# A change to a kernel

A Trainium2 kernel in Tile. Each change is traced through the code before it is run; then its result is given, and at the end why.

## The inputs

From the reference program:

~~~python
kernel_name = 'mk_adj_preln_d2_adj_512_5e125e'
~~~

The reference program's inputs, by name, type and shape:

~~~text
x: float32 [128, 128, 512]
adj: float32 [128, 128, 128]
L0_gnn_W1: float32 [1024, 512]
L0_gnn_b1: float32 [1024]
L0_gnn_gamma: float32 [1024]
L0_gnn_beta: float32 [1024]
L0_gnn_W2: float32 [512, 1024]
L0_gnn_b2: float32 [512]
L1_gnn_W: float32 [512, 1024]
~~~

## The kernel

This version passes the check below.

~~~python
from contextlib import ExitStack
import concourse.bass as bass
import concourse.tile as tile
from concourse import mybir
from concourse._compat import with_exitstack
FP = mybir.dt.float32
AF = mybir.ActivationFunctionType
ALU = mybir.AluOpType
AX = mybir.AxisListType
PSUM = bass.MemoryType.PSUM
DRAM = bass.MemoryType.DRAM
EPS_LN = 1e-5
EPS_DEG = 1e-6
TINY = 1.1754943508222875e-38
@with_exitstack
def gnn_kernel(
    ctx: ExitStack,
    tc: tile.TileContext,
    x: bass.AP,
    adj: bass.AP,
    w1t: bass.AP,
    b1: bass.AP,
    gamma: bass.AP,
    beta: bass.AP,
    w2t: bass.AP,
    b2: bass.AP,
    wt: bass.AP,
    out: bass.AP,
):
    nc = tc.nc
    N, C, D = x.shape
    DH = w1t.shape[1]
    P = 128
    KD, KH = D // P, DH // P
    assert C == P and D == 512 and DH == 2 * D
    const = ctx.enter_context(tc.tile_pool(name="const", bufs=1))
    pool = ctx.enter_context(tc.tile_pool(name="pool", bufs=2))
    dram = ctx.enter_context(tc.tile_pool(name="dram", bufs=3, space=DRAM))
    psum = ctx.enter_context(tc.tile_pool(name="psum", bufs=7, space=PSUM))
    psmall = ctx.enter_context(tc.tile_pool(name="psmall", bufs=1, space=PSUM))
    def bank(name):
        return psum.tile([P, 512], FP, tag="ps", name=name)
    X, ADJ, ADJB = {}, {}, {}
    B = 32
    Q = P // B
    def load_blocks(dst, src):
        for j in range(Q):
            nc.sync.dma_start(
                out=dst[B * j : B * (j + 1), :].rearrange("b (i a) -> b i a", a=B),
                in_=src.rearrange("(i b) (j a) -> j b i a", b=B, a=B)[j],
            )
    def spread_blocks(dst, src, width, tag):
        K = width // P
        t = pool.tile([P, width], FP, tag=tag + "bt", name="bt")
        nc.vector.transpose(t, src)
        d = dram.tile([P, width], FP, tag=tag + "d", name="scratch")
        nc.sync.dma_start(out=d, in_=t)
        for jj in range(Q):
            for i in range(Q):
                nc.sync.dma_start(
                    out=dst[B * jj : B * (jj + 1), :, B * i : B * (i + 1)],
                    in_=d[B * i : B * (i + 1)].rearrange("a (j k b) -> j a k b", j=Q, k=K)[jj],
                )
    def load(b):
        X[b] = pool.tile([P, D], FP, tag="x", name="x_t", bufs=5)
        ADJ[b] = pool.tile([P, P], FP, tag="adj", name="adj_t", bufs=4)
        ADJB[b] = pool.tile([P, P], FP, tag="adjb", name="adjb", bufs=4)
        nc.sync.dma_start(out=ADJ[b], in_=adj[b])
        load_blocks(ADJB[b], adj[b])
        nc.sync.dma_start(out=X[b], in_=x[b])
    w1 = const.tile([P, KD, DH], FP, name="w1")
    w2 = const.tile([P, KH, D], FP, name="w2")
    w3 = const.tile([P, 2 * KD, D], FP, name="w3")
    b1_bc = const.tile([P, DH], FP, name="b1_bc")
    b2_bc = const.tile([P, D], FP, name="b2_bc")
    gb = const.tile([P, 2, KH], FP, name="gb")
    nc.scalar.dma_start(out=w1, in_=w1t.rearrange("(k p) h -> p k h", p=P))
    nc.scalar.dma_start(out=b1_bc, in_=b1.partition_broadcast(P))
    for jj in range(Q):
        part = slice(B * jj, B * (jj + 1))
        for i, v in enumerate((gamma, beta)):
            src = v.rearrange("(l a) (j h) -> j a h l", a=B, j=Q)[jj]
            for h in range(2):
                nc.gpsimd.dma_start(out=gb[part, i, 4 * h : 4 * h + 4], in_=src[:, h, :])
        nc.gpsimd.dma_start(out=w2[part], in_=w2t.rearrange("(j k a) o -> j a k o", j=Q, a=B)[jj])
    nc.gpsimd.dma_start(out=b2_bc, in_=b2.partition_broadcast(P))
    for jj in range(Q):
        nc.gpsimd.dma_start(out=w3[B * jj : B * (jj + 1), :KD, :],
                            in_=wt[:D].rearrange("(j k a) o -> j a k o", j=Q, a=B)[jj])
    nc.gpsimd.dma_start(out=w3[:, KD:, :], in_=wt[D:].rearrange("(k p) o -> p k o", p=P))
    eps = const.tile([P, 1], FP, name="eps")
    nc.vector.memset(eps, EPS_LN)
    betas = const.tile([P, KH, P], FP, name="betas")
    c0 = const.tile([P, D], FP, name="c0")
    def prepare_w2():
        nc.vector.tensor_copy(betas, gb[:, 1, :].unsqueeze(2).to_broadcast([P, KH, P]))
        pc = bank("pc")
        for k in range(KH):
            nc.tensor.matmul(pc, betas[:, k, :], w2[:, k, :], start=(k == 0), stop=(k == KH - 1))
        nc.vector.tensor_copy(c0, pc)
        for k in range(KH):
            nc.vector.tensor_scalar(w2[:, k, :], w2[:, k, :], gb[:, 0, k : k + 1], None, ALU.mult)
    def ln_stats(src, width, tag):
        st = pool.tile([P, width // 512, 6], FP, tag=tag + "st", name="st")
        for i in range(width // 512):
            nc.vector.bn_stats(st[:, i, :], src[:, i * 512 : (i + 1) * 512])
        mv = pool.tile([P, 2], FP, tag=tag + "mv", name="mv", bufs=3)
        nc.vector.bn_aggr(mv, st.rearrange("p i s -> p (i s)"))
        sd = pool.tile([P, 1], FP, tag=tag + "sd", name="sd", bufs=3)
        nc.scalar.activation(sd, mv[:, 1:2], AF.Sqrt, bias=eps)
        return mv, sd
    def ln_scale(mv, sd, tag):
        rs = pool.tile([P, 2], FP, tag=tag + "rs", name="rs", bufs=3)
        nc.vector.reciprocal(rs[:, 0:1], sd)
        nc.vector.scalar_tensor_tensor(rs[:, 1:2], mv[:, 0:1], -1.0, rs[:, 0:1], ALU.mult, ALU.mult)
        return rs
    def ln_relu(dst, src, mv, sd, tag):
        rs = ln_scale(mv, sd, tag)
        nc.scalar.activation(dst, src, AF.Relu, bias=rs[:, 1:2], scale=rs[:, 0:1])
    ST1, ST2, ST3 = {}, {}, {}
    HT, ANB, ANT, SB, S, DN = ({} for _ in range(6))
    H0, XB, Z1, R, NT, G, X1, H3, H3T, AGT = ({} for _ in range(10))
    def stats_and_incidence(b):
        ST1[b] = ln_stats(X[b], D, "l1")
        a = ADJ.pop(b)
        deg = pool.tile([P, 1], FP, tag="deg", name="deg")
        nc.vector.tensor_reduce(deg, a, AX.X, ALU.add)
        rdeg = pool.tile([P, 1], FP, tag="rdeg", name="rdeg")
        nc.vector.tensor_scalar(rdeg, deg, EPS_DEG, None, ALU.max)
        nc.vector.reciprocal(rdeg, rdeg)
        an = pool.tile([P, P], FP, tag="an", name="an")
        nc.vector.tensor_scalar(an, a, rdeg, None, ALU.mult)
        d = dram.tile([P, P], FP, tag="and", name="an_scratch")
        nc.sync.dma_start(out=d, in_=an)
        ANB[b] = pool.tile([P, P], FP, tag="anb", name="anb")
        load_blocks(ANB[b], d)
        at = pool.tile([P, P], FP, tag="adjt", name="adjt")
        nc.vector.transpose(at, ADJB.pop(b))
        HT[b] = pool.tile([P, P], FP, tag="ht", name="ht", bufs=3)
        cnt = pool.tile([P, 1], FP, tag="cnt", name="cnt")
        nc.vector.tensor_scalar(HT[b], at, 0.0, None, ALU.not_equal, ALU.add, accum_out=cnt)
        be = pool.tile([P, 1], FP, tag="be", name="be")
        nc.vector.tensor_scalar(be, cnt, 1.0, None, ALU.max)
        nc.vector.reciprocal(be, be)
        SB[b] = pool.tile([P, P + 1], FP, tag="sb", name="sb", bufs=3)
        nc.vector.tensor_scalar(SB[b][:, :P], HT[b], be, None, ALU.mult)
        nc.vector.tensor_copy(SB[b][:, P : P + 1], at[:, 0:1])
    def norm_and_transposes(b):
        H0[b] = pool.tile([P, D], FP, tag="h0", name="h0", bufs=4)
        ln_relu(H0[b], X[b], *ST1.pop(b), "l1")
        ANT[b] = pool.tile([P, P], FP, tag="ant", name="ant", bufs=13)
        nc.vector.transpose(ANT[b], ANB.pop(b))
        XB[b] = pool.tile([P, D], FP, tag="xb", name="xb", bufs=11)
        nc.gpsimd.tensor_tensor(XB[b], X.pop(b), H0[b], ALU.add)
    def node_matrix(b):
        ps = psmall.tile([P, P + 1], FP, tag="ps_s", name="ps_s")
        nc.tensor.matmul(ps, HT.pop(b), SB.pop(b), start=True, stop=True)
        S[b] = pool.tile([P, P], FP, tag="s", name="s", bufs=11)
        nc.scalar.activation(S[b], ps[:, :P], AF.Copy)
        dn = pool.tile([P, 1], FP, tag="dn", name="dn")
        nc.vector.tensor_copy(dn, ps[:, P : P + 1])
        inv = pool.tile([P, 1], FP, tag="inv", name="inv")
        nc.vector.tensor_scalar(inv, dn, TINY, None, ALU.max)
        nc.vector.reciprocal(inv, inv)
        DN[b] = pool.tile([P, 1], FP, tag="dinv", name="dinv", bufs=11)
        nc.vector.scalar_tensor_tensor(DN[b], dn, 0.0, inv, ALU.is_gt, ALU.mult)
    def conv1_nodes(b):
        pz = bank("pz1")
        h = H0.pop(b)
        for k in range(KD):
            nc.tensor.matmul(pz[:, k * P : (k + 1) * P], h[:, k * P : (k + 1) * P], S[b],
                             start=True, stop=True)
        Z1[b] = pool.tile([P, KD, P], FP, tag="z1", name="z1")
        nc.scalar.activation(Z1[b].rearrange("p k c -> p (k c)"), pz, AF.Copy)
    def conv1_weights(b):
        z = Z1.pop(b)
        R[b] = pool.tile([P, DH], FP, tag="r", name="r", bufs=4)
        for j in range(DH // 512):
            cols = slice(j * 512, (j + 1) * 512)
            po = bank("po1")
            for k in range(KD):
                nc.tensor.matmul(po, z[:, k, :], w1[:, k, cols], start=(k == 0), stop=(k == KD - 1))
            nc.vector.scalar_tensor_tensor(R[b][:, cols], po, DN[b], b1_bc[:, cols], ALU.mult, ALU.add)
        nc.scalar.activation(R[b], R[b], AF.Relu)
    def inner_stats(b):
        ST2[b] = ln_stats(R[b], DH, "l2")
    def inner_norm(b):
        mv, sd = ST2.pop(b)
        rs = pool.tile([P, 1], FP, tag="l2rs", name="l2rs")
        nc.vector.reciprocal(rs, sd)
        nc.vector.tensor_scalar(R[b], R[b], mv[:, 0:1], rs, ALU.subtract, ALU.mult)
    def inner_transposes(b):
        NT[b] = pool.tile([P, KH, P], FP, tag="nt", name="nt", bufs=3)
        spread_blocks(NT[b], R.pop(b), DH, "n")
    def conv2_weights(b):
        n = NT.pop(b)
        pg = bank("pg")
        for k in range(KH):
            nc.tensor.matmul(pg, n[:, k, :], w2[:, k, :], start=(k == 0), stop=(k == KH - 1))
        G[b] = pool.tile([P, D], FP, tag="g", name="g")
        nc.vector.tensor_tensor(G[b], pg, c0, ALU.add)
        nc.gpsimd.tensor_tensor(XB[b], XB[b], b2_bc, ALU.add)
    def conv2_nodes(b):
        py = bank("py")
        nc.tensor.matmul(py, S.pop(b), G.pop(b), start=True, stop=True)
        X1[b] = pool.tile([P, D], FP, tag="x1", name="x1", bufs=5)
        nc.vector.scalar_tensor_tensor(X1[b], py, DN.pop(b), XB.pop(b), ALU.mult, ALU.add)
        ST3[b] = ln_stats(X1[b], D, "l3")
    def norm_layer1(b):
        H3[b] = pool.tile([P, D], FP, tag="h3", name="h3", bufs=3)
        ln_relu(H3[b], X1[b], *ST3.pop(b), "l3")
        H3T[b] = pool.tile([P, KD, P], FP, tag="h3t", name="h3t", bufs=4)
        spread_blocks(H3T[b], H3[b], D, "h")
    def aggregate(b):
        h, an = H3.pop(b), ANT.pop(b)
        pa = bank("pag")
        for k in range(KD):
            nc.tensor.matmul(pa[:, k * P : (k + 1) * P], h[:, k * P : (k + 1) * P], an,
                             start=True, stop=True)
        AGT[b] = pool.tile([P, KD, P], FP, tag="agt", name="agt")
        nc.scalar.activation(AGT[b].rearrange("p k c -> p (k c)"), pa, AF.Copy)
    def finish(b):
        h, g = H3T.pop(b), AGT.pop(b)
        po = bank("po2")
        for k in range(2 * KD):
            lhs = h[:, k, :] if k < KD else g[:, k - KD, :]
            nc.tensor.matmul(po, lhs, w3[:, k, :], start=(k == 0), stop=(k == 2 * KD - 1))
        o = pool.tile([P, D], FP, tag="o", name="o", bufs=3)
        nc.vector.scalar_tensor_tensor(o, po, 0.0, X1.pop(b), ALU.max, ALU.add)
        nc.sync.dma_start(out=out[b], in_=o)
    ahead = 2
    stages = [
        (0, load),
        (ahead, stats_and_incidence),
        (ahead + 1, norm_and_transposes),
        (ahead + 2, node_matrix),
        (ahead + 3, conv1_nodes),
        (ahead + 4, conv1_weights),
        (ahead + 5, inner_stats),
        (ahead + 6, inner_norm),
        (ahead + 7, inner_transposes),
        (ahead + 9, conv2_weights),
        (ahead + 10, conv2_nodes),
        (ahead + 11, norm_layer1),
        (ahead + 12, aggregate),
        (ahead + 13, finish),
    ]
    for t in range(N + stages[-1][0]):
        if t == ahead + 5:
            prepare_w2()
        if t < N:
            load(t)
        for lag, stage in reversed(stages[1:]):
            if 0 <= t - lag < N:
                stage(t - lag)
_OUT = ((128, 128, 512), "float32")
def kernel(x, adj, L0_gnn_W1, L0_gnn_b1, L0_gnn_gamma, L0_gnn_beta, L0_gnn_W2, L0_gnn_b2, L1_gnn_W):
    import numpy as np
    import concourse.bacc as bacc
    from concourse.bass_utils import run_bass_kernel_spmd
    given = {
        "x": np.asarray(x),
        "adj": np.asarray(adj),
        "w1t": np.asarray(L0_gnn_W1).T,
        "b1": np.asarray(L0_gnn_b1),
        "gamma": np.asarray(L0_gnn_gamma).reshape(-1, 128).T,
        "beta": np.asarray(L0_gnn_beta).reshape(-1, 128).T,
        "w2t": np.asarray(L0_gnn_W2).T,
        "b2": np.asarray(L0_gnn_b2),
        "wt": np.asarray(L1_gnn_W).T,
    }
    nc = bacc.Bacc("TRN2", target_bir_lowering=False, num_devices=1)
    arrays, args = {}, []
    for name, a in given.items():
        a = np.ascontiguousarray(a)
        arrays[f"in_{name}_dram"] = a
        args.append(nc.dram_tensor(f"in_{name}_dram", a.shape, mybir.dt.from_np(a.dtype), kind="ExternalInput").ap())
    shape, dtype = _OUT
    args.append(nc.dram_tensor("out_dram", shape, mybir.dt.from_np(np.dtype(dtype)), kind="ExternalOutput").ap())
    with tile.TileContext(nc) as tc:
        gnn_kernel(tc, *args)
    r = run_bass_kernel_spmd(nc, [arrays], core_ids=[0])
    return r.results[0]["out_dram"]
~~~

## The check

Each version is built for the chip and then run in the instruction-level simulator with its race detector on. The run must end, and the outputs must be finite and agree with the reference within bounds. A version can fail by a data race, a semaphore race, a deadlock, NaN or inf, wrong values, a read of memory that it has not written, or a refusal by the build. The simulator fills memory that was never written with NaN and refuses most reads of bytes that still belong to an earlier tile. Tile gives a tile its slot at its first write; tiles of one tag take their slots in the order in which the code first writes them, while other ready work may be reordered; a deadlock over slots is found when the kernel is built.

## Change 1, to the kernel above

~~~diff
--- before.py
+++ after.py
@@ -31,228 +31,452 @@
     N, C, D = x.shape
     DH = w1t.shape[1]
     P = 128
+    B = 32
+    Q = P // B
     KD, KH = D // P, DH // P
-    assert C == P and D == 512 and DH == 2 * D
+    NP = N // 2
+    assert C == P and D == 512 and DH == 2 * D and N % 2 == 0
+    ADD, SUB, MUL, MAX = ALU.add, ALU.subtract, ALU.mult, ALU.max
     const = ctx.enter_context(tc.tile_pool(name="const", bufs=1))
     pool = ctx.enter_context(tc.tile_pool(name="pool", bufs=2))
     dram = ctx.enter_context(tc.tile_pool(name="dram", bufs=3, space=DRAM))
-    psum = ctx.enter_context(tc.tile_pool(name="psum", bufs=7, space=PSUM))
-    psmall = ctx.enter_context(tc.tile_pool(name="psmall", bufs=1, space=PSUM))
+    psum = ctx.enter_context(tc.tile_pool(name="psum", bufs=6, space=PSUM))
     def bank(name):
-        return psum.tile([P, 512], FP, tag="ps", name=name)
+        return psum.tile([P, 512], FP, tag="w", name=name)
+    def small_bank(name):
+        return psum.tile([P, 512], FP, tag="n", name=name, bufs=2)
     X, ADJ, ADJB = {}, {}, {}
-    B = 32
-    Q = P // B
     def load_blocks(dst, src):
         for j in range(Q):
             nc.sync.dma_start(
-                out=dst[B * j : B * (j + 1), :].rearrange("b (i a) -> b i a", a=B),
-                in_=src.rearrange("(i b) (j a) -> j b i a", b=B, a=B)[j],
+                out=dst[B * j : B * (j + 1)].rearrange("b g (i a) -> b g i a", a=B),
+                in_=src.rearrange("g (i b) (j a) -> j b g i a", b=B, a=B)[j],
             )
-    def spread_blocks(dst, src, width, tag):
-        K = width // P
-        t = pool.tile([P, width], FP, tag=tag + "bt", name="bt")
-        nc.vector.transpose(t, src)
-        d = dram.tile([P, width], FP, tag=tag + "d", name="scratch")
-        nc.sync.dma_start(out=d, in_=t)
-        for jj in range(Q):
-            for i in range(Q):
-                nc.sync.dma_start(
-                    out=dst[B * jj : B * (jj + 1), :, B * i : B * (i + 1)],
-                    in_=d[B * i : B * (i + 1)].rearrange("a (j k b) -> j a k b", j=Q, k=K)[jj],
-                )
-    def load(b):
-        X[b] = pool.tile([P, D], FP, tag="x", name="x_t", bufs=5)
-        ADJ[b] = pool.tile([P, P], FP, tag="adj", name="adj_t", bufs=4)
-        ADJB[b] = pool.tile([P, P], FP, tag="adjb", name="adjb", bufs=4)
-        nc.sync.dma_start(out=ADJ[b], in_=adj[b])
-        load_blocks(ADJB[b], adj[b])
-        nc.sync.dma_start(out=X[b], in_=x[b])
-    w1 = const.tile([P, KD, DH], FP, name="w1")
-    w2 = const.tile([P, KH, D], FP, name="w2")
-    w3 = const.tile([P, 2 * KD, D], FP, name="w3")
+    def load(p):
+        pair = slice(2 * p, 2 * p + 2)
+        ADJ[p] = pool.tile([P, 2, P], FP, tag="adj", name="adj_t", bufs=1)
+        ADJB[p] = pool.tile([P, 2, P], FP, tag="adjb", name="adjb", bufs=1)
+        X[p] = pool.tile([P, 2, D], FP, tag="x", name="x_t", bufs=4)
+        nc.sync.dma_start(out=ADJ[p], in_=adj[pair].rearrange("g c e -> c g e"))
+        load_blocks(ADJB[p], adj[pair])
+        nc.sync.dma_start(out=X[p], in_=x[pair].rearrange("g c d -> c g d"))
     b1_bc = const.tile([P, DH], FP, name="b1_bc")
     b2_bc = const.tile([P, D], FP, name="b2_bc")
     gb = const.tile([P, 2, KH], FP, name="gb")
-    nc.scalar.dma_start(out=w1, in_=w1t.rearrange("(k p) h -> p k h", p=P))
-    nc.scalar.dma_start(out=b1_bc, in_=b1.partition_broadcast(P))
-    for jj in range(Q):
-        part = slice(B * jj, B * (jj + 1))
-        for i, v in enumerate((gamma, beta)):
-            src = v.rearrange("(l a) (j h) -> j a h l", a=B, j=Q)[jj]
-            for h in range(2):
-                nc.gpsimd.dma_start(out=gb[part, i, 4 * h : 4 * h + 4], in_=src[:, h, :])
-        nc.gpsimd.dma_start(out=w2[part], in_=w2t.rearrange("(j k a) o -> j a k o", j=Q, a=B)[jj])
-    nc.gpsimd.dma_start(out=b2_bc, in_=b2.partition_broadcast(P))
-    for jj in range(Q):
-        nc.gpsimd.dma_start(out=w3[B * jj : B * (jj + 1), :KD, :],
-                            in_=wt[:D].rearrange("(j k a) o -> j a k o", j=Q, a=B)[jj])
-    nc.gpsimd.dma_start(out=w3[:, KD:, :], in_=wt[D:].rearrange("(k p) o -> p k o", p=P))
     eps = const.tile([P, 1], FP, name="eps")
     nc.vector.memset(eps, EPS_LN)
-    betas = const.tile([P, KH, P], FP, name="betas")
+    def operands(tag, k, n):
+        return {m: const.tile([P, k, n], FP, name=tag + m)
+                for m in ("b11", "b21", "b22", "t1", "t2", "t3", "t4")}
+    w1, w2, w3 = operands("w1", 2, 512), operands("w2", 4, 256), operands("w3", 2, 512)
+    BLOCKS = (("b11", 0, 0), ("t3", 0, 1), ("b22", 1, 1), ("b21", 1, 0))
+    def load_w1():
+        for m, rows, cols in BLOCKS:
+            nc.scalar.dma_start(
+                out=w1[m],
+                in_=w1t[256 * rows : 256 * rows + 256, 512 * cols : 512 * cols + 512]
+                .rearrange("(k p) h -> p k h", p=P))
+    def load_small():
+        nc.sync.dma_start(out=b1_bc, in_=b1.partition_broadcast(P))
+        for jj in range(Q):
+            for i, v in enumerate((gamma, beta)):
+                src = v.rearrange("(l a) (j h) -> j a h l", a=B, j=Q)[jj]
+                for h in range(2):
+                    nc.sync.dma_start(out=gb[B * jj : B * (jj + 1), i, 4 * h : 4 * h + 4],
+                                      in_=src[:, h, :])
+        nc.sync.dma_start(out=b2_bc, in_=b2.partition_broadcast(P))
+    def load_w2():
+        for jj in range(Q):
+            src = w2t.rearrange("(j k a) o -> j a k o", j=Q, a=B)[jj]
+            for m, rows, cols in BLOCKS:
+                nc.gpsimd.dma_start(
+                    out=w2[m][B * jj : B * (jj + 1)],
+                    in_=src[:, 4 * rows : 4 * rows + 4, 256 * cols : 256 * cols + 256])
+    def load_w3():
+        for jj in range(Q):
+            src = wt.rearrange("(n j k a) o -> j a n k o", n=2, j=Q, a=B)[jj]
+            for m, rows, cols in BLOCKS:
+                nc.gpsimd.dma_start(out=w3[m][B * jj : B * (jj + 1)],
+                                    in_=src[:, cols, 2 * rows : 2 * rows + 2, :])
+    def weight_sums(w, eng):
+        eng.tensor_tensor(w["t1"], w["t3"], w["b11"], SUB)
+        nc.gpsimd.tensor_tensor(w["t3"], w["b22"], w["t3"], SUB)
+        eng.tensor_tensor(w["t2"], w["b22"], w["t1"], SUB)
+        eng.tensor_tensor(w["t4"], w["b21"], w["t2"], SUB)
     c0 = const.tile([P, D], FP, name="c0")
     def prepare_w2():
-        nc.vector.tensor_copy(betas, gb[:, 1, :].unsqueeze(2).to_broadcast([P, KH, P]))
-        pc = bank("pc")
+        pc = small_bank("pc")
         for k in range(KH):
-            nc.tensor.matmul(pc, betas[:, k, :], w2[:, k, :], start=(k == 0), stop=(k == KH - 1))
+            betas = pool.tile([P, P], FP, tag="betas", name="betas")
+            nc.vector.tensor_copy(betas, gb[:, 1, k : k + 1].to_broadcast([P, P]))
+            for cols, ms in enumerate((("b11", "b21"), ("t3", "b22"))):
+                nc.tensor.matmul(pc[:, 256 * cols : 256 * cols + 256], betas,
+                                 w2[ms[k // 4]][:, k % 4, :], start=(k == 0 and cols == 0),
+                                 stop=(k == KH - 1), skip_group_check=True)
         nc.vector.tensor_copy(c0, pc)
-        for k in range(KH):
-            nc.vector.tensor_scalar(w2[:, k, :], w2[:, k, :], gb[:, 0, k : k + 1], None, ALU.mult)
-    def ln_stats(src, width, tag):
+        for m, rows in (("t3", 0), ("b11", 0), ("b22", 1), ("b21", 1)):
+            for k in range(4):
+                nc.scalar.activation(w2[m][:, k, :], w2[m][:, k, :], AF.Copy,
+                                     scale=gb[:, 0, 4 * rows + k : 4 * rows + k + 1])
+        weight_sums(w2, nc.vector)
+    def ln_stats(src, mv, tag):
+        width = src.shape[-1]
         st = pool.tile([P, width // 512, 6], FP, tag=tag + "st", name="st")
         for i in range(width // 512):
             nc.vector.bn_stats(st[:, i, :], src[:, i * 512 : (i + 1) * 512])
-        mv = pool.tile([P, 2], FP, tag=tag + "mv", name="mv", bufs=3)
         nc.vector.bn_aggr(mv, st.rearrange("p i s -> p (i s)"))
-        sd = pool.tile([P, 1], FP, tag=tag + "sd", name="sd", bufs=3)
-        nc.scalar.activation(sd, mv[:, 1:2], AF.Sqrt, bias=eps)
-        return mv, sd
-    def ln_scale(mv, sd, tag):
-        rs = pool.tile([P, 2], FP, tag=tag + "rs", name="rs", bufs=3)
-        nc.vector.reciprocal(rs[:, 0:1], sd)
-        nc.vector.scalar_tensor_tensor(rs[:, 1:2], mv[:, 0:1], -1.0, rs[:, 0:1], ALU.mult, ALU.mult)
+    def ln_scale(mv, tag):
+        sd = pool.tile([P, 2], FP, tag=tag + "sd", name="sd")
+        nc.scalar.activation(sd, mv[:, :, 1], AF.Sqrt, bias=eps)
+        rs = pool.tile([P, 2, 2], FP, tag=tag + "rs", name="rs")
+        nc.vector.reciprocal(rs[:, 0, :], sd)
+        nc.vector.scalar_tensor_tensor(rs[:, 1, :], mv[:, :, 0], -1.0, rs[:, 0, :], MUL, MUL)
         return rs
-    def ln_relu(dst, src, mv, sd, tag):
-        rs = ln_scale(mv, sd, tag)
-        nc.scalar.activation(dst, src, AF.Relu, bias=rs[:, 1:2], scale=rs[:, 0:1])
-    ST1, ST2, ST3 = {}, {}, {}
-    HT, ANB, ANT, SB, S, DN = ({} for _ in range(6))
-    H0, XB, Z1, R, NT, G, X1, H3, H3T, AGT = ({} for _ in range(10))
-    def stats_and_incidence(b):
-        ST1[b] = ln_stats(X[b], D, "l1")
-        a = ADJ.pop(b)
-        deg = pool.tile([P, 1], FP, tag="deg", name="deg")
-        nc.vector.tensor_reduce(deg, a, AX.X, ALU.add)
-        rdeg = pool.tile([P, 1], FP, tag="rdeg", name="rdeg")
-        nc.vector.tensor_scalar(rdeg, deg, EPS_DEG, None, ALU.max)
-        nc.vector.reciprocal(rdeg, rdeg)
-        an = pool.tile([P, P], FP, tag="an", name="an")
-        nc.vector.tensor_scalar(an, a, rdeg, None, ALU.mult)
-        d = dram.tile([P, P], FP, tag="and", name="an_scratch")
-        nc.sync.dma_start(out=d, in_=an)
-        ANB[b] = pool.tile([P, P], FP, tag="anb", name="anb")
-        load_blocks(ANB[b], d)
-        at = pool.tile([P, P], FP, tag="adjt", name="adjt")
-        nc.vector.transpose(at, ADJB.pop(b))
-        HT[b] = pool.tile([P, P], FP, tag="ht", name="ht", bufs=3)
-        cnt = pool.tile([P, 1], FP, tag="cnt", name="cnt")
-        nc.vector.tensor_scalar(HT[b], at, 0.0, None, ALU.not_equal, ALU.add, accum_out=cnt)
-        be = pool.tile([P, 1], FP, tag="be", name="be")
-        nc.vector.tensor_scalar(be, cnt, 1.0, None, ALU.max)
-        nc.vector.reciprocal(be, be)
-        SB[b] = pool.tile([P, P + 1], FP, tag="sb", name="sb", bufs=3)
-        nc.vector.tensor_scalar(SB[b][:, :P], HT[b], be, None, ALU.mult)
-        nc.vector.tensor_copy(SB[b][:, P : P + 1], at[:, 0:1])
-    def norm_and_transposes(b):
-        H0[b] = pool.tile([P, D], FP, tag="h0", name="h0", bufs=4)
-        ln_relu(H0[b], X[b], *ST1.pop(b), "l1")
-        ANT[b] = pool.tile([P, P], FP, tag="ant", name="ant", bufs=13)
-        nc.vector.transpose(ANT[b], ANB.pop(b))
-        XB[b] = pool.tile([P, D], FP, tag="xb", name="xb", bufs=11)
-        nc.gpsimd.tensor_tensor(XB[b], X.pop(b), H0[b], ALU.add)
-    def node_matrix(b):
-        ps = psmall.tile([P, P + 1], FP, tag="ps_s", name="ps_s")
-        nc.tensor.matmul(ps, HT.pop(b), SB.pop(b), start=True, stop=True)
-        S[b] = pool.tile([P, P], FP, tag="s", name="s", bufs=11)
-        nc.scalar.activation(S[b], ps[:, :P], AF.Copy)
-        dn = pool.tile([P, 1], FP, tag="dn", name="dn")
-        nc.vector.tensor_copy(dn, ps[:, P : P + 1])
-        inv = pool.tile([P, 1], FP, tag="inv", name="inv")
-        nc.vector.tensor_scalar(inv, dn, TINY, None, ALU.max)
+    def seven(w, left, kk, n, hooks, fill):
+        A, Bb, Cc = bank("pA"), bank("pB"), bank("pC")
+        A, Bb, Cc = A[:, :n], Bb[:, :n], Cc[:, :n]
+        def product(dst, lhs, rhs, first):
+            for k in range(kk):
+                nc.tensor.matmul(dst, left[lhs](k), w[rhs][:, k, :], start=(first and k == 0),
+                                 stop=(k == kk - 1), skip_group_check=True)
+        for name, dst, lhs, rhs, first in (
+            ("p1", A, "a11", "b11", True),
+            ("p2", Bb, "a12", "b21", True),
+            ("p6", A, "s2", "t2", False),
+            ("p5", Cc, "s1", "t1", True),
+            ("p7", A, "s3", "t3", False),
+            ("fill", None, None, None, None),
+            ("p4", A, "a22", "t4", False),
+            ("p3", Cc, "s4", "b22", False),
+        ):
+            if dst is None:
+                for f in fill:
+                    f()
+            else:
+                product(dst, lhs, rhs, first)
+            if hooks["bg"]:
+                for f in hooks["bg"].pop(0):
+                    f()
+            if name in hooks:
+                hooks[name](A, Bb, Cc)
+    MV, RS = {}, {}
+    HT, ANT, SB, S, DN = ({} for _ in range(5))
+    H0, L1, R, NT, L2, G, X1, H3, H3T, L3, GB, OP, PZ, PS = ({} for _ in range(14))
+    def stats(p, kind, g):
+        if (kind, p) not in MV:
+            MV[kind, p] = pool.tile([P, 2, 2], FP, tag=f"mv{kind}", name="mv")
+        src = R[p][g] if kind == 2 else (X if kind == 1 else X1)[p][:, g, :]
+        ln_stats(src, MV[kind, p][:, g, :], f"l{kind}")
+    def scales(p, kind):
+        RS[kind, p] = ln_scale(MV.pop((kind, p)), f"l{kind}")
+    def prep_adj(p):
+        a = ADJ.pop(p)
+        deg = pool.tile([P, 2], FP, tag="deg", name="deg")
+        nc.vector.tensor_reduce(deg, a, AX.X, ADD)
+        nc.vector.tensor_scalar(deg, deg, EPS_DEG, None, MAX)
+        nc.vector.reciprocal(deg, deg)
+        nc.vector.tensor_tensor(a, a, deg.unsqueeze(2).to_broadcast([P, 2, P]), MUL)
+        d = dram.tile([2, P, P], FP, tag="and", name="an_scratch")
+        nc.sync.dma_start(out=d.rearrange("g c e -> c g e"), in_=a)
+        anb = pool.tile([P, 2, P], FP, tag="anb", name="anb", bufs=1)
+        load_blocks(anb, d)
+        ANT[p] = anb
+    def prep_incidence(p, part):
+        if part == 0:
+            at = pool.tile([P, 2, P], FP, tag="ht", name="adjt", bufs=1)
+            nc.vector.transpose(at.rearrange("p g c -> p (g c)"),
+                                ADJB.pop(p).rearrange("p g c -> p (g c)"))
+            SB[p] = pool.tile([P, 2, P + 1], FP, tag="sb", name="sb", bufs=1)
+            nc.vector.tensor_copy(SB[p][:, :, P : P + 1], at[:, :, 0:1])
+            nc.vector.tensor_scalar(at, at, 0.0, None, ALU.not_equal)
+            HT[p] = at
+            return
+        cnt = pool.tile([P, 2], FP, tag="cnt", name="cnt")
+        nc.vector.tensor_reduce(cnt, HT[p], AX.X, ADD)
+        nc.vector.tensor_scalar(cnt, cnt, 1.0, None, MAX)
+        nc.vector.reciprocal(cnt, cnt)
+        nc.vector.tensor_tensor(SB[p][:, :, :P], HT[p], cnt.unsqueeze(2).to_broadcast([P, 2, P]), MUL)
+    def prep_norm(p, g):
+        rs = RS[1, p]
+        if g == 0:
+            H0[p] = pool.tile([P, 2, D], FP, tag="h0", name="h0", bufs=1)
+        nc.scalar.activation(H0[p][:, g, :], X[p][:, g, :], AF.Relu,
+                             bias=rs[:, 1, g : g + 1], scale=rs[:, 0, g : g + 1])
+    def residual(p, g):
+        nc.gpsimd.tensor_tensor(X[p][:, g, :], X[p][:, g, :], H0[p][:, g, :], ADD)
+        nc.gpsimd.tensor_tensor(X[p][:, g, :], X[p][:, g, :], b2_bc, ADD)
+    def prep_ant(p):
+        anb = ANT[p]
+        ANT[p] = pool.tile([P, 2, P], FP, tag="ant", name="ant", bufs=5)
+        nc.vector.transpose(ANT[p].rearrange("p g c -> p (g c)"), anb.rearrange("p g c -> p (g c)"))
+    def node_matrix(p):
+        ps = small_bank("ps_s")
+        sb, ht = SB.pop(p), HT.pop(p)
+        for g in range(2):
+            nc.tensor.matmul(ps[:, g * 256 : g * 256 + P + 1], ht[:, g, :], sb[:, g, :],
+                             start=True, stop=True)
+        v = ps.rearrange("p (g c) -> p g c", g=2)
+        S[p] = pool.tile([P, 2, P], FP, tag="s", name="s", bufs=3)
+        nc.scalar.activation(S[p], v[:, :, :P], AF.Copy)
+        inv = pool.tile([P, 2], FP, tag="inv", name="inv")
+        nc.vector.tensor_scalar(inv, v[:, :, P], TINY, None, MAX)
         nc.vector.reciprocal(inv, inv)
-        DN[b] = pool.tile([P, 1], FP, tag="dinv", name="dinv", bufs=11)
-        nc.vector.scalar_tensor_tensor(DN[b], dn, 0.0, inv, ALU.is_gt, ALU.mult)
-    def conv1_nodes(b):
-        pz = bank("pz1")
-        h = H0.pop(b)
-        for k in range(KD):
-            nc.tensor.matmul(pz[:, k * P : (k + 1) * P], h[:, k * P : (k + 1) * P], S[b],
-                             start=True, stop=True)
-        Z1[b] = pool.tile([P, KD, P], FP, tag="z1", name="z1")
-        nc.scalar.activation(Z1[b].rearrange("p k c -> p (k c)"), pz, AF.Copy)
-    def conv1_weights(b):
-        z = Z1.pop(b)
-        R[b] = pool.tile([P, DH], FP, tag="r", name="r", bufs=4)
-        for j in range(DH // 512):
-            cols = slice(j * 512, (j + 1) * 512)
-            po = bank("po1")
+        DN[p] = pool.tile([P, 2], FP, tag="dinv", name="dinv", bufs=4)
+        nc.vector.scalar_tensor_tensor(DN[p], v[:, :, P], 0.0, inv, ALU.is_gt, MUL)
+    def left_tiles(tag, names, k):
+        return {m: pool.tile([P, k, P], FP, tag=tag + m, name=tag + m, bufs=1) for m in names}
+    def chunked(tiles):
+        return {m: (lambda k, t=t: t[:, k, :]) for m, t in tiles.items()}
+    def conv1_nodes(p):
+        h = H0[p]
+        pz = []
+        for g in range(2):
+            z = small_bank("pz")
             for k in range(KD):
-                nc.tensor.matmul(po, z[:, k, :], w1[:, k, cols], start=(k == 0), stop=(k == KD - 1))
-            nc.vector.scalar_tensor_tensor(R[b][:, cols], po, DN[b], b1_bc[:, cols], ALU.mult, ALU.add)
-        nc.scalar.activation(R[b], R[b], AF.Relu)
-    def inner_stats(b):
-        ST2[b] = ln_stats(R[b], DH, "l2")
-    def inner_norm(b):
-        mv, sd = ST2.pop(b)
-        rs = pool.tile([P, 1], FP, tag="l2rs", name="l2rs")
-        nc.vector.reciprocal(rs, sd)
-        nc.vector.tensor_scalar(R[b], R[b], mv[:, 0:1], rs, ALU.subtract, ALU.mult)
-    def inner_transposes(b):
-        NT[b] = pool.tile([P, KH, P], FP, tag="nt", name="nt", bufs=3)
-        spread_blocks(NT[b], R.pop(b), DH, "n")
-    def conv2_weights(b):
-        n = NT.pop(b)
-        pg = bank("pg")
-        for k in range(KH):
-            nc.tensor.matmul(pg, n[:, k, :], w2[:, k, :], start=(k == 0), stop=(k == KH - 1))
-        G[b] = pool.tile([P, D], FP, tag="g", name="g")
-        nc.vector.tensor_tensor(G[b], pg, c0, ALU.add)
-        nc.gpsimd.tensor_tensor(XB[b], XB[b], b2_bc, ALU.add)
-    def conv2_nodes(b):
-        py = bank("py")
-        nc.tensor.matmul(py, S.pop(b), G.pop(b), start=True, stop=True)
-        X1[b] = pool.tile([P, D], FP, tag="x1", name="x1", bufs=5)
-        nc.vector.scalar_tensor_tensor(X1[b], py, DN.pop(b), XB.pop(b), ALU.mult, ALU.add)
-        ST3[b] = ln_stats(X1[b], D, "l3")
-    def norm_layer1(b):
-        H3[b] = pool.tile([P, D], FP, tag="h3", name="h3", bufs=3)
-        ln_relu(H3[b], X1[b], *ST3.pop(b), "l3")
-        H3T[b] = pool.tile([P, KD, P], FP, tag="h3t", name="h3t", bufs=4)
-        spread_blocks(H3T[b], H3[b], D, "h")
-    def aggregate(b):
-        h, an = H3.pop(b), ANT.pop(b)
-        pa = bank("pag")
-        for k in range(KD):
-            nc.tensor.matmul(pa[:, k * P : (k + 1) * P], h[:, k * P : (k + 1) * P], an,
-                             start=True, stop=True)
-        AGT[b] = pool.tile([P, KD, P], FP, tag="agt", name="agt")
-        nc.scalar.activation(AGT[b].rearrange("p k c -> p (k c)"), pa, AF.Copy)
-    def finish(b):
-        h, g = H3T.pop(b), AGT.pop(b)
-        po = bank("po2")
-        for k in range(2 * KD):
-            lhs = h[:, k, :] if k < KD else g[:, k - KD, :]
-            nc.tensor.matmul(po, lhs, w3[:, k, :], start=(k == 0), stop=(k == 2 * KD - 1))
-        o = pool.tile([P, D], FP, tag="o", name="o", bufs=3)
-        nc.vector.scalar_tensor_tensor(o, po, 0.0, X1.pop(b), ALU.max, ALU.add)
-        nc.sync.dma_start(out=out[b], in_=o)
-    ahead = 2
-    stages = [
-        (0, load),
-        (ahead, stats_and_incidence),
-        (ahead + 1, norm_and_transposes),
-        (ahead + 2, node_matrix),
-        (ahead + 3, conv1_nodes),
-        (ahead + 4, conv1_weights),
-        (ahead + 5, inner_stats),
-        (ahead + 6, inner_norm),
-        (ahead + 7, inner_transposes),
-        (ahead + 9, conv2_weights),
-        (ahead + 10, conv2_nodes),
-        (ahead + 11, norm_layer1),
-        (ahead + 12, aggregate),
-        (ahead + 13, finish),
-    ]
-    for t in range(N + stages[-1][0]):
-        if t == ahead + 5:
-            prepare_w2()
-        if t < N:
-            load(t)
-        for lag, stage in reversed(stages[1:]):
-            if 0 <= t - lag < N:
-                stage(t - lag)
+                nc.tensor.matmul(z[:, k * P : (k + 1) * P], h[:, g, k * P : (k + 1) * P],
+                                 S[p][:, g, :], start=True, stop=True)
+            pz.append(z.rearrange("p (k c) -> p k c", k=KD))
+        PZ[p] = pz
+    def conv1_left(p):
+        pz = PZ.pop(p)
+        l = left_tiles("z", ("a11", "a12", "a22", "s1", "s2", "s3", "s4"), 2)
+        nc.scalar.activation(l["a11"], pz[0][:, :2], AF.Copy)
+        nc.scalar.activation(l["a22"], pz[1][:, 2:], AF.Copy)
+        nc.scalar.activation(l["a12"], pz[0][:, 2:], AF.Copy)
+        nc.vector.tensor_tensor(l["s1"], pz[1][:, :2], l["a22"], ADD)
+        nc.vector.tensor_tensor(l["s3"], l["a11"], pz[1][:, :2], SUB)
+        nc.gpsimd.tensor_tensor(l["s2"], l["s1"], l["a11"], SUB)
+        nc.gpsimd.tensor_tensor(l["s4"], l["a12"], l["s2"], SUB)
+        L1[p] = chunked(l)
+    def conv1_weights(p, bg, fill):
+        dn = DN[p]
+        ra, rb = (pool.tile([P, DH], FP, tag="r", name="r", bufs=4) for _ in range(2))
+        R[p] = [ra, rb]
+        lo, hi = slice(0, 512), slice(512, 1024)
+        da, db = dn[:, 0:1], dn[:, 1:2]
+        stt = nc.vector.scalar_tensor_tensor
+        def p7(A, Bb, Cc):
+            nc.scalar.activation(rb[:, hi], A, AF.Copy, scale=db)
+            stt(rb[:, hi], Cc, db, rb[:, hi], MUL, ADD)
+            nc.gpsimd.tensor_tensor(rb[:, hi], rb[:, hi], b1_bc[:, hi], ADD)
+        def p3(A, Bb, Cc):
+            stt(ra[:, hi], Cc, da, ra[:, hi], MUL, ADD)
+            for h in (lo, hi):
+                nc.gpsimd.tensor_tensor(ra[:, h], ra[:, h], b1_bc[:, h], ADD)
+        seven(w1, L1.pop(p), 2, 512, {
+            "bg": bg,
+            "p1": lambda A, Bb, Cc: nc.scalar.activation(ra[:, lo], A, AF.Copy, scale=da),
+            "p2": lambda A, Bb, Cc: stt(ra[:, lo], Bb, da, ra[:, lo], MUL, ADD),
+            "p6": lambda A, Bb, Cc: nc.scalar.activation(ra[:, hi], A, AF.Copy, scale=da),
+            "p7": p7,
+            "p4": lambda A, Bb, Cc: stt(rb[:, lo], A, db, b1_bc[:, lo], MUL, ADD),
+            "p3": p3,
+        }, fill)
+    def inner_relu(p, g):
+        nc.scalar.activation(R[p][g], R[p][g], AF.Relu)
+    def inner_norm(p, g):
+        rs = RS[2, p]
+        nc.scalar.activation(R[p][g], R[p][g], AF.Identity, bias=rs[:, 1, g : g + 1],
+                             scale=rs[:, 0, g : g + 1])
+    def inner_transpose(p, g):
+        t = pool.tile([P, Q, B, KH], FP, tag="r", name="bt", bufs=4)
+        nc.vector.transpose(t.rearrange("p j b k -> p j k b"),
+                            R[p][g].rearrange("p (j k b) -> p j k b", j=Q, k=KH))
+        d = dram.tile([P, DH], FP, tag="nd", name="n_scratch")
+        nc.sync.dma_start(out=d, in_=t.rearrange("p j b k -> p (j b k)"))
+        nt = pool.tile([P, P, KH], FP, tag="r", name="nt", bufs=4)
+        for jj in range(Q):
+            nc.sync.dma_start(
+                out=nt[B * jj : B * (jj + 1)].rearrange("a (i b) k -> a i (b k)", b=B),
+                in_=d.rearrange("(i a) (j e) -> j a i e", a=B, j=Q)[jj])
+        NT[p, g] = nt
+    def conv2_left(p, *names):
+        if p not in L2:
+            L2[p] = {m: pool.tile([P, 4, P], FP, tag="n" + m, name="n" + m, bufs=1)
+                     for m in ("a11", "a12", "a22", "s1", "s2", "s3", "s4")}
+        l = L2[p]
+        na, nb = (NT[p, g].rearrange("p c k -> p k c") if (p, g) in NT else None for g in range(2))
+        tt, copy = nc.vector.tensor_tensor, nc.scalar.activation
+        for m in names:
+            if m == "a11":
+                copy(l[m], na[:, :4], AF.Copy)
+            elif m == "a12":
+                copy(l[m], na[:, 4:], AF.Copy)
+            elif m == "a22":
+                copy(l[m], nb[:, 4:], AF.Copy)
+            elif m == "s1":
+                tt(l[m], nb[:, :4], nb[:, 4:], ADD)
+            elif m == "s2":
+                tt(l[m], l["s1"], l["a11"], SUB)
+            elif m == "s3":
+                tt(l[m], na[:, :4], nb[:, :4], SUB)
+            elif m == "s4":
+                nc.gpsimd.tensor_tensor(l[m], l["a12"], l["s2"], SUB)
+    def conv2_weights(p, bg, fill):
+        G[p] = g = pool.tile([P, 2, D], FP, tag="g", name="g", bufs=1)
+        lo, hi = slice(0, 256), slice(256, 512)
+        tt, copy = nc.vector.tensor_tensor, nc.scalar.activation
+        def p7(A, Bb, Cc):
+            copy(g[:, 1, hi], A, AF.Copy)
+            tt(g[:, 1, hi], Cc, g[:, 1, hi], ADD)
+            nc.gpsimd.tensor_tensor(g[:, 1, hi], g[:, 1, hi], c0[:, hi], ADD)
+        def p3(A, Bb, Cc):
+            tt(g[:, 0, hi], Cc, g[:, 0, hi], ADD)
+            nc.gpsimd.tensor_tensor(g[:, 0, :], g[:, 0, :], c0, ADD)
+        seven(w2, chunked(L2.pop(p)), 4, 256, {
+            "bg": bg,
+            "p1": lambda A, Bb, Cc: copy(g[:, 0, lo], A, AF.Copy),
+            "p2": lambda A, Bb, Cc: tt(g[:, 0, lo], Bb, g[:, 0, lo], ADD),
+            "p6": lambda A, Bb, Cc: copy(g[:, 0, hi], A, AF.Copy),
+            "p7": p7,
+            "p4": lambda A, Bb, Cc: tt(g[:, 1, lo], A, c0[:, lo], ADD),
+            "p3": p3,
+        }, fill)
+    def conv2_nodes(p):
+        g, s = G.pop(p), S.pop(p)
+        for i in (1, 0):
+            py = small_bank("py")
+            nc.tensor.matmul(py, s[:, i, :], g[:, i, :], start=True, stop=True)
+            PS[p, i] = py
+    def conv2_out(p, g):
+        if p not in X1:
+            X1[p] = pool.tile([P, 2, D], FP, tag="x1", name="x1", bufs=3)
+        nc.vector.scalar_tensor_tensor(X1[p][:, g, :], PS.pop((p, g)), DN[p][:, g : g + 1],
+                                       X[p][:, g, :], MUL, ADD)
+    def layer1_norm(p, g):
+        rs = RS[3, p]
+        if p not in H3:
+            H3[p] = pool.tile([P, 2, D], FP, tag="h3", name="h3", bufs=1)
+        nc.scalar.activation(H3[p][:, g, :], X1[p][:, g, :], AF.Relu,
+                             bias=rs[:, 1, g : g + 1], scale=rs[:, 0, g : g + 1])
+    def layer1_transpose(p, g):
+        t = pool.tile([P, Q, B, KD], FP, tag="hbt", name="hbt")
+        nc.vector.transpose(t.rearrange("p j b k -> p j k b"),
+                            H3[p][:, g, :].rearrange("p (j k b) -> p j k b", j=Q, k=KD))
+        d = dram.tile([P, D], FP, tag="hd", name="h_scratch")
+        nc.sync.dma_start(out=d, in_=t.rearrange("p j b k -> p (j b k)"))
+        if p not in H3T:
+            H3T[p] = pool.tile([P, 2, P, KD], FP, tag="h3t", name="h3t")
+        for jj in range(Q):
+            nc.sync.dma_start(
+                out=H3T[p][B * jj : B * (jj + 1), g].rearrange("a (i b) k -> a i (b k)", b=B),
+                in_=d.rearrange("(i a) (j e) -> j a i e", a=B, j=Q)[jj])
+    def layer1_left(p):
+        t = H3T.pop(p)
+        na, nb = (t[:, g].rearrange("p c k -> p k c") for g in range(2))
+        l = left_tiles("h", ("s1", "s2", "s3", "s4"), 2)
+        nc.vector.tensor_tensor(l["s1"], nb[:, :2], nb[:, 2:], ADD)
+        nc.vector.tensor_tensor(l["s3"], na[:, :2], nb[:, :2], SUB)
+        nc.gpsimd.tensor_tensor(l["s2"], l["s1"], na[:, :2], SUB)
+        nc.gpsimd.tensor_tensor(l["s4"], na[:, 2:], l["s2"], SUB)
+        L3[p] = chunked(l) | {
+            "a11": lambda k: t[:, 0, :, k],
+            "a12": lambda k: t[:, 0, :, 2 + k],
+            "a22": lambda k: t[:, 1, :, 2 + k],
+        }
+    def layer1_weights(p, bg, fill):
+        GB[p] = gb_t = pool.tile([P, 2, D], FP, tag="gb", name="gb_t", bufs=1)
+        o = pool.tile([P, D], FP, tag="oa", name="oa", bufs=1)
+        tt, copy = nc.vector.tensor_tensor, nc.scalar.activation
+        def p7(A, Bb, Cc):
+            copy(gb_t[:, 1, :], A, AF.Copy)
+            tt(gb_t[:, 1, :], Cc, gb_t[:, 1, :], ADD)
+        def p3(A, Bb, Cc):
+            tt(gb_t[:, 0, :], Cc, gb_t[:, 0, :], ADD)
+            OP[p] = A, Bb, o
+        seven(w3, L3.pop(p), 2, 512, {
+            "bg": bg,
+            "p1": lambda A, Bb, Cc: copy(o, A, AF.Copy),
+            "p6": lambda A, Bb, Cc: copy(gb_t[:, 0, :], A, AF.Copy),
+            "p7": p7,
+            "p3": p3,
+        }, fill)
+    def aggregate(p):
+        A, Bb, o = OP[p]
+        g, an = GB.pop(p), ANT.pop(p)
+        nc.tensor.matmul(A, an[:, 1, :], g[:, 1, :], start=False, stop=True, skip_group_check=True)
+        nc.tensor.matmul(Bb, an[:, 0, :], g[:, 0, :], start=False, stop=True, skip_group_check=True)
+    def finish(p):
+        A, Bb, o = OP.pop(p)
+        x1 = X1[p]
+        nc.vector.scalar_tensor_tensor(x1[:, 1, :], A, 0.0, x1[:, 1, :], MAX, ADD)
+        nc.vector.tensor_tensor(o, Bb, o, ADD)
+        nc.vector.scalar_tensor_tensor(x1[:, 0, :], o, 0.0, x1[:, 0, :], MAX, ADD)
+        nc.sync.dma_start(out=out[2 * p : 2 * p + 2].rearrange("g c d -> c g d"), in_=x1)
+    def at(p, f, *a):
+        return [lambda: f(p, *a)] if 0 <= p < NP else []
+    def run(stage, p, bg, fill):
+        if 0 <= p < NP:
+            stage(p, bg, fill)
+            return
+        for i, fs in enumerate(bg):
+            for f in (fill if i == 5 else []) + fs:
+                f()
+    def step(t):
+        run(conv1_weights, t, [
+            at(t + 2, load) + at(t - 2, stats, 3, 1) + at(t - 1, conv2_left, "a11")
+            + at(t - 2, stats, 3, 0),
+            at(t - 2, scales, 3) + at(t - 1, conv2_left, "a12", "s3"),
+            at(t - 2, layer1_norm, 1) + at(t - 1, conv2_left, "s2", "s4"),
+            at(t - 2, layer1_norm, 0) + at(t - 2, layer1_transpose, 1),
+            at(t - 2, layer1_transpose, 0),
+            [],
+            at(t - 3, finish),
+            at(t - 1, conv2_left, "a22"),
+        ], at(t - 3, aggregate) + at(t + 1, node_matrix))
+        run(conv2_weights, t - 1, [
+            at(t, inner_relu, 1) + at(t + 2, prep_adj),
+            at(t, stats, 2, 1),
+            at(t, inner_relu, 0) + at(t - 2, layer1_left),
+            at(t + 1, prep_norm, 0) + at(t, stats, 2, 0),
+            at(t, scales, 2) + at(t + 1, prep_norm, 1),
+            at(t, inner_norm, 1) + at(t + 2, prep_incidence, 0),
+            at(t + 1, conv1_left),
+            at(t, inner_norm, 0) + at(t, inner_transpose, 1),
+        ], at(t + 1, conv1_nodes))
+        run(layer1_weights, t - 2, [
+            at(t + 2, prep_incidence, 1) + at(t + 1, residual, 1),
+            at(t, inner_transpose, 0) + at(t + 1, residual, 0),
+            at(t + 2, prep_ant) + at(t + 2, stats, 1, 0),
+            at(t + 2, stats, 1, 1),
+            at(t + 2, scales, 1),
+            [],
+            at(t - 1, conv2_out, 1) + at(t - 1, conv2_out, 0),
+            at(t, conv2_left, "s1"),
+        ], at(t - 1, conv2_nodes))
+    with tc.manual_schedule():
+        load_w1()
+        load(0)
+        load(1)
+        load_small()
+        prep_incidence(0, 0)
+        prep_incidence(0, 1)
+        stats(0, 1, 0)
+        stats(0, 1, 1)
+        scales(0, 1)
+        prep_norm(0, 0)
+        prep_norm(0, 1)
+        node_matrix(0)
+        weight_sums(w1, nc.vector)
+        conv1_nodes(0)
+        conv1_left(0)
+        load_w2()
+        load_w3()
+        residual(0, 1)
+        residual(0, 0)
+        prep_incidence(1, 0)
+        prep_incidence(1, 1)
+        stats(1, 1, 0)
+        stats(1, 1, 1)
+        scales(1, 1)
+        for p in (0, 1):
+            prep_adj(p)
+            prep_ant(p)
+        step(0)
+        prepare_w2()
+        weight_sums(w3, nc.gpsimd)
+        for t in range(1, NP + 3):
+            step(t)
 _OUT = ((128, 128, 512), "float32")
 def kernel(x, adj, L0_gnn_W1, L0_gnn_b1, L0_gnn_gamma, L0_gnn_beta, L0_gnn_W2, L0_gnn_b2, L1_gnn_W):
     import numpy as np
~~~

### Trace

1. Hunks in order:
   - Pairs of batches (NP = 64) replace single batches. PSUM becomes tag `w` (6 banks) plus tag `n` (2 banks).
   - `load_blocks` takes a pair. `load` writes `adj` (bufs=1), `adjb` (bufs=1) and `x` (bufs=4), all on the sync queue.
   - Weights are split into `b11,t3,b22,b21` plus sums `t1,t2,t3,t4`. `prepare_w2` is rewritten.
   - `seven` computes seven products in three banks, with hooks.
   - The inner transposes go through `bt`/`nt`, which share tag `r` (4 slots) with `ra`/`rb`.
   - The layer 1 weights are applied before aggregation.
   - The stage table gives way to `step(t)`, and a prologue runs inside `with tc.manual_schedule():`.

2. PSUM capacity. Tag `w` at 6 and tag `n` at 2 make 8 banks of 2 KiB, exactly the eight that exist. The banks held across a step are layer 1's `A, Bb` in `OP` until `finish`; the next conv1 takes three more, making five. Tag `n` holds two `pz`, two `py`, one `ps_s` or one `pc` at a time. It fits.

3. SBUF bytes per partition.
   - Const: three weight sets of 7 x 4096 = 86016; `b1_bc` 4096, `b2_bc` 2048, `c0` 2048, `gb` 64, `eps` 32. Sum 94304.
   - Pool: adj 1024, adjb 1024, x 16384, betas 1024, anb 1024, ht 1024, sb 1056, h0 4096, ant 5120, s 3072, z 7168, r 16384, n 14336, g 4096, x1 12288, h3 4096, hbt 4096, h3t 8192, h-sums 4096, gb 4096, oa 2048. Sum 115744.
   - Small tiles, rounded to 32 B: 1152.
   - Total 211200, against about 212,800. It fits by about 1,600 bytes.

4. Is the seven-product algebra right? t1 = b12-b11, t3 = b22-b12, t2 = b22-t1, t4 = b21-t2. Bank A runs P1, P1+P6, +P7, +P4, and P4 = a22(b21-t2) carries the needed sign. C12 reads A after p6 plus Cc holding P5+P3. C22 reads A after p7 plus Cc holding P5. C11 is P1 plus Bb. The `p1`, `p6` and `p7` hooks are placed at those points, so the sums agree.

5. Accumulation bits. `start=(first and k == 0)` clears only the first product in each of A, Bb and Cc. In `prepare_w2` the second half starts with `start=False` on bits that the first matmul just cleared, so it overwrites. The Trainium skill's PSUM page describes exactly this: one `first_mm` clears the whole bank, and later groups on disjoint columns overwrite. `aggregate` adds onto A and Bb with bits set. Closed.

6. Operand legality. `s1` reads `pz[1]` in PSUM and `a22` in SBUF; `s3` likewise has one PSUM input. The gpsimd operations (`s2`, `s4`, `residual`, bias adds, the sums of `weight_sums` that run there) use SBUF only. `DN` reads `v` in PSUM and `inv` in SBUF.

7. Layouts. `nt[32j+a, 32i+b, k]` = R[32i+b, 256j+32k+a], and w2's partition (j,a) chunk k is feature 256j+32k+a. `gb` uses k = 4h+l for the same feature. For w3, `(n j k a)` gives k = 4, with n picking the output half; H3T has feature 128j+32k+a. `an[:, 1, :]` as the stationary operand gives adj times g. These match.

8. Steady-state slots, middle trip t = 10. `load(12)` writes `adj`; its predecessor ADJ[11] was last read by `prep_adj(11)` in step 9. `ant` holds pairs 8..12 after `aggregate(7)`: 5 slots. `x` holds 9..12: 4 slots. In tag `r`, nt(9,0) and nt(9,1) plus ra, rb make 4; the `nt` tiles are finished with by `conv2_left "a22"`, ahead of the next `bt`. `ht` and `sb` for pair 12 come after `node_matrix(11)`. On the last trips the `at` guards drop out-of-range work, and `run` still calls fill at i == 5.

9. Prologue slots. `load(0)` then `load(1)` come first. `ADJ[1] = pool.tile(..., tag="adj", bufs=1)` is written by `nc.sync.dma_start(out=ADJ[p], ...)`. With one slot, that DMA needs ADJ[0] released. Who reads ADJ[0] last? Only `prep_adj(0)`: `tensor_reduce(deg, a, ...)`, the in-place multiply, and the scratch store. It stands at the prologue's end, after `prep_incidence(1, 0)`.

10. Does the same question sink `adjb`? ADJB[1] needs only `prep_incidence(0, 0)`, whose input is ADJB[0], issued on sync earlier. Vector can reach it while sync waits, so per-engine ordering allows this one.

11. Following `adj` by engine, with each engine in written order under `manual_schedule`:
    - Sync: ADJ[0], ADJB[0], X[0], then ADJ[1] (waits for release of ADJ[0]), then ADJB[1], X[1], `load_small`.
    - Vector: incidence 0, stats 0, `weight_sums(w1)`, conv1_left(0), then `prep_incidence(1, 0)`, whose transpose reads `ADJB.pop(1)`.
    
    That transpose waits for the ADJB[1] DMA, which sits behind ADJ[1] on sync. ADJ[1] waits for `prep_adj(0)`, which sits behind the same transpose on vector. The circle is closed: vector transpose -> ADJB[1] DMA -> ADJ[1] DMA -> ADJ[0] release -> `prep_adj(0)` -> vector transpose. Even the scratch store that `prep_adj(0)` makes from ADJ[0] is itself later on sync than ADJ[1].

12. Could anything break it? Only reordering of sync work, alone or with vector work, would. The code of `manual_schedule` is not printed; its name and the hand-interleaved hooks indicate the written order is kept. `load_small` is caught behind too, so `residual(0, 1)` lacks `b2_bc`.

13. Weighing: arithmetic, layouts, bits and space hold. The cycle over the single `adj` slot is met in the prologue before any step and does not depend on timing if order is kept. The forecast is a deadlock, found when the kernel is built; the remaining doubt is whether the manual schedule may reorder.

Verdict before the run: it deadlocks (chance of passing: 17 in 100).

### Result

The version deadlocked.

~~~text
DeadlockException: Deadlock detected!
Tile adj_t_108 (needed by I-111, InstDMACopy from kernel.py::60) is waiting for a slot of tag 'adj' of pool 'pool' (bufs=1); all of that tag's slots are held by adj_t_99.
If the tiles on a line above must be live at the same time, raise bufs= for their tag or give some of them another tag.
  line 504, in kernel: with tile.TileContext(nc) as tc:
~~~

## Trying a fix

Steps 9 and 11 found this fault. The one `adj` slot is held by adj_t_99, which is ADJ[0]; adj_t_108 is ADJ[1], and I-111 is its DMA in `load(1)`. Running `prep_adj(0)` before `load(1)` frees the slot without more space.

~~~diff
--- before.py
+++ after.py
@@ -448,7 +448,8 @@
         load_w1()
         load(0)
-        load(1)
         load_small()
         prep_incidence(0, 0)
+        prep_adj(0)
+        load(1)
         prep_incidence(0, 1)
         stats(0, 1, 0)
@@ -470,7 +471,7 @@
         stats(1, 1, 1)
         scales(1, 1)
-        for p in (0, 1):
-            prep_adj(p)
-            prep_ant(p)
+        prep_ant(0)
+        prep_adj(1)
+        prep_ant(1)
         step(0)
         prepare_w2()
~~~

Both readers that free `adj` and `adjb` now precede `load(1)` on every queue, so neither single slot can close a circle. `prep_ant(0)` still precedes `prep_adj(1)`, which keeps `anb` at one slot, and no space is added. In `step`, `load(t + 2)` already follows `prep_adj(t + 1)`. The remaining risk is a second fault that the build stop hid, in a layout, a space total or a later slot. Chance of passing: 80 in 100.

The patched version passed the check.

The pass confirms the cure: the second load gets the `adj` slot after its last reader, and no later fault was hidden. The patched version was not run on a chip. On sync, pair 1's loads now follow the scratch store and the `anb` loads of `prep_adj(0)`. Giving `adj` two slots would add 1024 of the about 1,600 free bytes that step 3 counts; not run.

## Why change 1 failed

The rule, which the code and the message show: under `tc.manual_schedule()`, the last reader of the tile whose slot the next tile of its tag needs must not wait, through its queue or its inputs, on work that stands behind that next tile's first write. Writing that reader before the next first write, as the patch does, meets the rule. Whether a reader written later passes when it waits on nothing behind that write was not run. Before the change, `adj` and `adjb` had `bufs=4`, and the stage table with `ahead = 2` put `stats_and_incidence(b)` in the trip that loads `b + 2`, so in code order at most three tiles of each tag were live.

On a chip. The build stops while the instructions are being ordered, so no program exists and nothing reaches a chip.

The trace in hindsight. Steps 9 and 11 decided it, and both hold. The space total of step 3 recounts to 94304 + 115744 + 1152 = 211200 bytes, about 1,600 under about 212,800; the patch leaves it unchanged.

Step 12 rested on the unprinted `manual_schedule`; the result settles that nothing was reordered so as to free the slot. Step 10 cleared `adjb` under per-engine order. The message names only `adj`, and the patched version writes `prep_incidence(0, 0)` ahead of `load(1)`, so whether `adjb` alone would pass in the first order stays open. The steady-state slot counts of step 8 are borne out by the pass.

To carry over. Where a prologue in a manually ordered Tile kernel loads two items before consuming the first, find the last reader of the first item for each `bufs=1` tag, and check whether that reader stands behind anything that needs the second load, even if the steady-state loop fits in one slot.
